# A change to a kernel

A Trainium2 kernel in raw Bass. Each change is traced through the code before it is run; then its result is given, and at the end why.

## The inputs

From the reference program:

~~~python
kernel_name = 'mk_adaln_d1_jaxref_r8_2cc42c'
~~~

The reference program's inputs, by name, type and shape:

~~~text
L0_attn_x: float32 [4, 512, 128]
L0_attn_Wq: float32 [128, 128]
L0_attn_bq: float32 [128]
L0_attn_Wk: float32 [128, 128]
L0_attn_bk: float32 [128]
L0_attn_Wv: float32 [128, 128]
L0_attn_bv: float32 [128]
L0_attn_Wo: float32 [128, 128]
L0_attn_bo: float32 [128]
L0_ffn_Wm: float32 [128, 128]
L0_ffn_bm: float32 [128]
L0_ffn_expert_emb: float32 [16, 16]
L0_ffn_W1: float32 [16, 16, 64]
L0_ffn_b1: float32 [16, 64]
L0_ffn_W2: float32 [16, 64, 16]
L0_ffn_b2: float32 [16, 16]
L0_ffn_Wo: float32 [128, 128]
L0_ffn_bo: float32 [128]
L0_c: float32 [4, 128]
L0_wmod: float32 [128, 768]
~~~

## The kernel

This version passes the check below. Parts that the changes do not touch are left out, as marked.

~~~python
from contextlib import ExitStack
import numpy as np
import concourse.bass as bass
from concourse import mybir
ALU = mybir.AluOpType
ACT = mybir.ActivationFunctionType
AX = mybir.AxisListType
BF16 = mybir.dt.bfloat16
F32 = mybir.dt.float32
P = 128
NB, T, D = 4, 512, 128
TT = T // P
NH, HS = 16, 8
NR = HS // 2
NP = NH // 2
BLK = 64
NS = T // BLK
NG = 2
GP = NP // NG
VW = P // GP
FH, FD, NE, FI = 8, 16, 16, 64
NEP = NE // 2
HR = 32
# ... lines 24 to 26 left out
TAKEN = -3e38
BF16_ONES = float(np.array([0x3F803F80], np.uint32).view(np.float32)[0])
PARTS_L = (0, 0, 0, 1, 1, 2)
PARTS_R = (0, 1, 2, 0, 1, 0)
NC = len(PARTS_L)
SHIFT = 6
TROWS = NC * FD + 3
def columns(*widths):
    out, at = {}, 0
    for name, w in widths:
        out[name] = (at, at + w)
        at += w
    return out, at
A_COLS, A_W = columns(("we", P), ("wd", P), ("wv", D), ("cos", T), ("sin", T), ("be", 1), ("bd", 1),
# ... lines 41 to 47 stand in the diff
    (4, 0, GP, 2), (5, 0, GP, 2), (6, 0, GP, GP), (7, 0, GP, GP)]
# ... lines 49 to 55 stand in the diff
RING = 8
CONSUMED = NG * NS + 2 * len(STEPS)
GMS = 2 * FH
HALVES = 2 * len(STEPS)
MAXIMA = [[("max", g, u) for u in range(len(MAX_UNITS))] for g in range(NG)]
MAXIMA = MAXIMA[0] + MAXIMA[1][:6] + [("mT", 0)] + MAXIMA[1][6:] + [("mT", 1)]
CHUNKS = {}
for t in range(2, HALVES + 1):
# ... lines 64 to 76 stand in the diff
MISC_START["last"] = MISC_START["late"] + len(MISC["late"]) - MISC_N
assert MISC_N % 2 == 0
SOFT, EXPERT = NG * NU, len(STEPS) * EH
# ... lines 80 to 88 left out
def experts_at(b, last=False):
    if last:
        return UNITS * b + SOFT, CONSUMED * b + GROUPS["softmax"], "experts"
    return UNITS * b + 2 * SOFT, CONSUMED * b + 2 * GROUPS["softmax"], "softmax"
def weighted(n):
    hp, half = STEPS[n // 2]
# ... lines 95 to 97 left out
CREDIT = {
# ... lines 99 to 103 left out
def build(nc, x, pack_a, pack_b, w1_rows, shift_ones, out):
    with ExitStack() as ctx:
        def sb(name, shape, dt=F32):
            return ctx.enter_context(nc.sbuf_tensor(name, shape, dt))
        big = ctx.enter_context(nc.psum_tensor("big", [P, 4, T], F32))
        misc = ctx.enter_context(nc.psum_tensor("misc", [P, 2, T], F32))
        acc = ctx.enter_context(nc.psum_tensor("acc", [P, 2, T], F32))
        ca = sb("ca", [P, A_W])
        cb = sb("cb", [P, B_W])
        A = {k: ca[:, a:b] for k, (a, b) in A_COLS.items()}
        B = {k: cb[:, a:b] for k, (a, b) in B_COLS.items()}
# ... lines 115 to 118 left out
        tabled = sb("tabled", [P, 1])
# ... lines 120 to 128 left out
        wog = sb("wog", [P, D])
# ... lines 130 to 144 left out
        k_dense = sb("k_dense", [P, NP, T], BF16)
        qk_turned = [sb(f"qk_turned{j}", [P, BLK, NS], BF16) for j in range(3)]
        q_block = sb("q_block", [P, NP, 2, BLK * NS], BF16)
# ... lines 148 to 156 left out
        yT = sb("yT", [P, T])
        xb = sb("xb", [P, TT, D])
        x1 = sb("x1", [P, TT, D])
        x1b = sb("x1b", [P, TT, D])
        w1s = sb("w1s", [P, NE * FI], BF16)
        tf = sb("tf", [P, T])
        tp = [sb(f"tp{j}", [P, T], BF16) for j in range(3)]
        tstack = sb("tstack", [P, FH, T], BF16)
        lg = sb("lg", [P, TT * FH, NE])
        ex = sb("ex", [P, TT * FH, NE])
        first = sb("first", [P, TT * FH, NE])
        second = sb("second", [P, TT * FH, NE])
        top = sb("top", [P, TT * FH])
        tot = sb("tot", [P, TT * FH])
        rtot = sb("rtot", [P, TT * FH])
        wT = sb("wT", [P, T])
        gm = sb("gm", [P, GMS, T])
        combT = sb("combT", [P, 2, T])
# ... lines 175 to 181 stand in the diff
        w1f = gm[:, 4:6, :].rearrange("p a t -> p (a t)")
        w1p = gm[:, 6, :].bitcast(BF16)
        s = {n: ctx.enter_context(nc.semaphore(n)) for n in (
            "a_loaded", "b_loaded", "x0_loaded", "x_loaded", "w1_loaded", "ones_loaded",
            "zeroed", "cleared", "marks", "tabled", "shapes_ready", "exp_ready", "abs_ready", "sil_ready", "mod_ready",
            "gates_filled", "setup_link", "modb_ready", "w1_ready",
            "var_ready", "pow_ready", "xn_ready", "out_gates", "expert_gates", "xb_ready", "x1b_ready",
            "misc_filled", "misc_read", "ring_filled", "ring_read", "consumed", "acc_read",
# ... lines 190 to 199 stand in the diff
        def wait_bank_free(eng, here, name):
            eng.wait_ge(s["misc_read"], here[1] * MISC_N + use_of(here, name) + 1)
        def wait_filled(eng, here, name):
            eng.wait_ge(s["misc_filled"], here[1] * MISC_N + use_of(here, name) + 1)
        def wait_read(eng, here, name):
            eng.wait_ge(s["misc_read"], here[1] * MISC_N + use_of(here, name) + 1 + CREDIT["misc_read"])
        def wait_stacked(eng, stack, b):
# ... lines 207 to 209 left out
            eng.wait_ge(s[name], b * STACKED[stack] + CREDIT[name])
# ... lines 211 to 235 left out
        def _(sp):
# ... lines 237 to 252 left out
            def dense(dst, parts, at, done, b=None):
                last = -1
                for c, j in sorted(enumerate(parts), key=lambda x: x[1]):
                    if b is not None and j != last:
                        wait_part("rope_link", ROPE_LINKS, 1, b, j)
                        last = j
                    r = SHIFT + 2 * NR * c
                    sp.dma_start(dst[r:r + 2 * NR, :, :], qk[j][at:at + 64, :]).then_inc(s[done], 16)
            def stack_k(b):
                dense(k_dense, PARTS_R, 64, "k_dense_stacked", b)
            def stack_q_block(b):
                sp.wait_ge(s["qk_turned"], 3 * b + 3)
                for c, a in Q_BLOCKS[1]:
                    block_diagonal(sp, q_block, c, a, PARTS_L[c], 0, "q_block1")
            def stack_q(b, turn=None):
                wait_softmax_over(sp, b, turn)
                dense(q_dense, PARTS_L, 0, "q_dense_stacked")
            def stack_shift(b):
                for g in range(NG):
                    sp.wait_ge(s["nm_ready"], b * NG + g + 1 + CREDIT["nm_ready"])
# ... lines 273 to 277 left out
            def stack_tokens(b):
                last = -1
                for c, j in enumerate(PARTS_L):
# ... lines 281 to 290 stand in the diff
                    sp.dma_start(gm[:, n, :], src).then_inc(w_spread[n], 16)
# ... lines 292 to 298 stand in the diff
            stack_q_block(0)
            stack_q(0)
# ... lines 301 to 305 left out
            for b in range(NB - 2):
                here = ("loop", b)
                stack_k(b + 2)
                stack_tokens(b)
                stack_q_block(b + 2)
                spread_weights(here)
# ... lines 312 to 321 stand in the diff
            for t in (later_key, earlier_query, ident, identb):
                pool.memset(t[:, :], 0.0)
# ... lines 324 to 338 left out
            pool.memset(q_block[:].rearrange("r p a t -> r (p a t)").bitcast(F32), 0.0).then_inc(s["zeroed"], 1)
# ... lines 340 to 358 left out
            def rsqrt(n, norm):
                pool.wait_ge(s["var_ready"], n + 1)
                pool.tensor_tensor(rpow[:, norm, :], var[:, norm, :], minus_half[:, :], ALU.pow).then_inc(s["pow_ready"], 1)
            def fold_out(b, here=None):
                if here:
                    wait_read(pool, here, "ao")
                ready = s["out_gates"]
                pool.tensor_tensor(wog[:, :], B["woT"], gate[:, 0, b, :], ALU.mult).then_inc(ready, 1)
                pool.tensor_tensor(bog[:, :], B["bout"], gate[:, 0, b, :], ALU.mult).then_inc(ready, 1)
                pool.wait_ge(ready, 2 * b + 2)
                pool.tensor_tensor(xb[:, :, :], xs[:, b, :, :],
                                   bog[:, :].unsqueeze(1).to_broadcast([P, TT, D]), ALU.add).then_inc(s["xb_ready"], 1)
            def fold_experts(here):
                b = here[1]
                pool.wait_ge(s["misc_read"], b * MISC_N + MISC_START[here[0]] + CREDIT["misc_read"])
                ready = s["expert_gates"]
                pool.tensor_tensor(bofg[:, :], B["bof"], gate[:, 1, b, :], ALU.mult).then_inc(ready, 1)
                for k in range(2):
                    pool.tensor_tensor(wofg[:, k, :], wof[:, k, :], gate[:, 1, b, :], ALU.mult).then_inc(ready, 1)
            def add_bias(here):
                b = here[1]
                wait_read(pool, here, "ao")
# ... lines 381 to 387 stand in the diff
                    pool.wait_ge(s["gm_ready1"], b * (GMS // 2) + n // 2 + GMS // 2)
                    wait_taken(pool, b, n)
# ... lines 390 to 395 stand in the diff
            pool.wait_ge(s["ones_loaded"], 16)
            stack_k(0)
# ... lines 398 to 407 left out
            for b in range(NB - 2):
# ... lines 409 to 416 left out
                experts_out(b, K_BLOCKS)
            here = ("late", NB - 2)
            fold_experts(here)
# ... lines 420 to 429 stand in the diff
            act.sem_inc(s["biased"], CREDIT["biased"])
            act.wait_ge(s["a_loaded"], 16)
            act.activation(sil[:, 0, :], A["cT"], ACT.Exp, scale=-1.0).then_inc(s["exp_ready"], 1)
# ... lines 433 to 436 left out
            def transform(kind, phase, u, src, dst, func, scale):
                act.wait_ge(s["ring_filled"], phase[0] + u + 1)
                wait_slot_free(act, kind, phase, u)
                act.activation(dst, src, func, scale=scale).then_inc(s["ring_read"], 1)
# ... lines 441 to 447 left out
            def softmax(phase, between):
                for u in range(SOFT):
                    if u in between:
                        between[u]()
                    blk, _, n, per = SCORE_UNITS[u % NU]
                    w = per * (T - BLK * blk)
                    src = big[:, 2 * (u % 2):2 * (u % 2) + n // per, 0:w]
                    dst = ring[:, u % RING, 0:w * (n // per)].rearrange("p (k w) -> p k w", w=w)
                    transform("softmax", phase, u, src, dst, ACT.Exp, SCALE)
            def take_sums(phase):
                for g in range(NG):
                    wait_consumed(act, phase, NS * g + NS - 1)
# ... lines 460 to 466 stand in the diff
                _, half = weighted(n)
                wait_consumed(act, phase, n)
# ... lines 469 to 478 stand in the diff
                    n = u // 2 - 2
                    if b < SHARED and u % 2 and n > 0 and n % 2:
# ... lines 481 to 488 stand in the diff
            softmax(softmax_at(0), {TURN_AT: lambda: turn(1)})
            take_sums(softmax_at(0))
# ... lines 491 to 501 stand in the diff
            for n in ("misc_read", "nm_ready", "gm_ready0"):
                dve.sem_inc(s[n], CREDIT[n])
            def links(name, per, b, part=0, parts=1):
                done = [part * (per // parts)]
                def link(ins):
                    done[0] += 1
# ... lines 508 to 513 stand in the diff
                dve.memset(t[:].rearrange("r p t -> r (p t)").bitcast(F32), 0.0).then_inc(s["cleared"], 1)
            link(dve.memset(vals[:].rearrange("q p s w -> q (p s w)"), 0.0))
            dve.wait_ge(s["exp_ready"], 1)
            link(dve.tensor_scalar(sil[:, 1, :], sil[:, 0, :], 1.0, None, ALU.add))
            link(dve.reciprocal(sil[:, 0, :], sil[:, 1, :]))
            link(dve.tensor_tensor(sil[:, 2, :], sil[:, 0, :], A["cT"], ALU.mult))
            dve.tensor_copy(silb, sil[:, 2, :].unsqueeze(2).to_broadcast([P, NB, P])).then_inc(s["sil_ready"], 1)
# ... lines 521 to 547 left out
            def statistics(src, b, n, norm, link):
                dve.tensor_copy(modb[:, norm, :], mod[:, :, b]).then_inc(s["modb_ready"], 1)
                for t in range(TT):
                    ins = dve.bn_stats(stats[:, norm, t, :], src[:, t, :])
                link(ins)
                _, mean_e, dev_e, _, mean_o, dev_o = (stats[:, norm, :, k] for k in range(6))
                link(dve.tensor_tensor(rtmp[:, norm, :], mean_e, mean_o, ALU.subtract))
                dve.tensor_tensor(mean[:, norm, :], mean_e, mean_o, ALU.add)
                link(dve.scalar_tensor_tensor(out=var[:, norm, :], in0=dev_e, scalar=EPS * D, in1=dev_o,
                                              op0=ALU.add, op1=ALU.add))
                dve.tensor_scalar(mean[:, norm, :], mean[:, norm, :], 0.5, None, ALU.mult)
                link(dve.scalar_tensor_tensor(out=rtmp[:, norm, :], in0=rtmp[:, norm, :], scalar=0.25, in1=rtmp[:, norm, :],
                                              op0=ALU.mult, op1=ALU.mult))
                dve.scalar_tensor_tensor(out=var[:, norm, :], in0=var[:, norm, :], scalar=1.0 / D, in1=rtmp[:, norm, :],
                                         op0=ALU.mult, op1=ALU.add).then_inc(s["var_ready"], 1)
            def normalise(src, n, norm, link):
                dve.wait_ge(s["var_ready"], n + 1)
                dve.wait_ge(s["pow_ready"], n + 1)
                link(dve.tensor_tensor(rtmp[:, norm, :], rpow[:, norm, :], rpow[:, norm, :], ALU.mult))
                link(dve.scalar_tensor_tensor(out=rtmp[:, norm, :], in0=rtmp[:, norm, :], scalar=-0.5, in1=var[:, norm, :],
                                              op0=ALU.mult, op1=ALU.mult))
                link(dve.scalar_tensor_tensor(out=rstd[:, norm, :], in0=rtmp[:, norm, :], scalar=1.5, in1=rpow[:, norm, :],
                                              op0=ALU.add, op1=ALU.mult))
                for t in range(TT):
                    ins = dve.tensor_scalar(xn[:, t, :], src[:, t, :], mean[:, norm, t:t + 1], rstd[:, norm, t:t + 1],
                                            ALU.subtract, ALU.mult)
                ins.then_inc(s["xn_ready"], 1)
            def modulate(norm, dst, here, unit, n):
                scale, shift = modb[:, norm, 3 * norm + 1:3 * norm + 2], modb[:, norm, 3 * norm:3 * norm + 1]
                dve.wait_ge(s["modb_ready"], n + 1)
                wait_filled(dve, here, unit)
                dve.tensor_scalar(dst[:, :], bank(here, unit), scale, shift, ALU.mult, ALU.add).then_inc(s["misc_read"], 1)
# ... lines 580 to 611 left out
            def maximum(here, g, u):
# ... lines 613 to 616 left out
                src = bank(here, unit)[:, 0:n * w].rearrange("p (n w) -> p n w", w=w)
                dve.tensor_reduce(mx[:, g, k:k + n, blk], src, AX.X, ALU.max).then_inc(s["misc_read"], 1)
# ... lines 619 to 624 left out
            def shift(here, b, g):
# ... lines 626 to 628 left out
                dve.wait_ge(shift_stacked[g], 96 * b + CREDIT["shift_stacked0"])
                src = bank(here, unit)[0:GP * NS, 0:P]
                link(dve.tensor_scalar(nm[:, g, 0, :], src, -1.0, None, ALU.mult))
                dve.scalar_tensor_tensor(out=nmr[:, :], in0=src, scalar=-1.0, in1=nm[:, g, 0, :],
                                         op0=ALU.mult, op1=ALU.subtract).then_inc(s["misc_read"], 1)
                wait_read(dve, here, unit)
                link(dve.tensor_copy(nm[:, g, 1, :], nmr[:, :]))
                dve.tensor_tensor(nm[:, g, 2, :], nmr[:, :], nm[:, g, 1, :], ALU.subtract).then_inc(s["nm_ready"], 1)
            def divide(here, m, g):
# ... lines 638 to 642 left out
                link(dve.reciprocal(rden[:, g], rows[:, :, :, HS]))
                dve.tensor_tensor(y[:, :, g], rows[:, :, :, 0:HS].rearrange("p (t k) a d -> p t k a d", k=GP),
                                  rden[:, g].rearrange("p (t k) a -> p t k a", k=GP).unsqueeze(4)
                                  .to_broadcast([P, TT, GP, 2, HS]),
# ... lines 647 to 655 stand in the diff
                wait_read(dve, here, "ao")
            def tokens(here):
                b = here[1]
                link = links("split_link", SPLIT_LINKS, b)
                wait_filled(dve, here, "tT")
                dve.tensor_scalar(tf[:, :], bank(here, "tT"), B["bm"], None, ALU.add).then_inc(s["misc_read"], 1)
# ... lines 662 to 702 stand in the diff
                    dve.wait_ge(w_spread[k], 16 * here[1] + 16)
                dve.tensor_copy(wT[:, :], bank(here, "wT")).then_inc(s["misc_read"], 1)
# ... lines 705 to 711 stand in the diff
                        _, half = weighted(n)
                        wait_consumed(dve, phase, n)
                        dve.wait_ge(w_spread[n], 16 * b + 32)
                        dve.scalar_tensor_tensor(out=gm[:, n, :], in0=acc[:, n % 2, :], scalar=B["b2"][:, half:half + 1],
                                                 in1=gm[:, n, :], op0=ALU.add, op1=ALU.mult)\
                           .then_inc(s[f"gm_ready{n % 2}"], 1)
                    if n + 2 == CB0_AT:
# ... lines 719 to 728 stand in the diff
            here = ("first", 0)
            dve.wait_ge(s["x0_loaded"], 16)
            norm_link = links("ln_link", LN_LINKS, 0)
# ... lines 732 to 740 left out
            norm_link = links("ln_link", LN_LINKS, 1)
# ... lines 742 to 750 left out
            for b in range(NB - 2):
                here = ("loop", b)
                turn_output(here)
                norm_link = links("ln_link", 2 * LN_LINKS, b + 1)
# ... lines 755 to 765 left out
                take_weights(here)
                divide(here, b + 1, 1)
                values(here, b + 2, b)
# ... lines 769 to 774 stand in the diff
            normalise(x1, 2 * NB - 2, 1, norm_link)
            modulate(1, hT2, here, "x1T", 2 * NB - 2)
            tokens(here)
            route(here)
# ... lines 779 to 796 stand in the diff
                return pe.matmul(dst, lhsT, rhs, start=start, stop=stop)
            pe.wait_ge(s["a_loaded"], 16)
            pe.wait_ge(s["sil_ready"], 1)
            for k in range(6):
                ins = matmul(big[:, 0, NB * k:NB * k + NB], A["wmod"][:, D * k:D * k + D], sil[:, 2, :])
            ins.then_inc(s["mod_ready"], 1)
            for k, at in enumerate((2, 5)):
                for b in range(NB):
                    ins = matmul(big[:, 1 + k, D * b:D * b + D], silb[:, b, :], A["wmod"][:, D * at:D * at + D])
            ins.then_inc(s["gates_filled"], 1)
            pe.wait_ge(s["shapes_ready"], 7)
            def filled(ins):
                ins.then_inc(s["misc_filled"], 1)
            def transposed(here, unit, tiles):
                wait_bank_free(pe, here, unit)
                for t, src in enumerate(tiles):
                    ins = pe.transpose(bank(here, unit)[0:P, P * t:P * t + P], src, ident[:, :])
# ... lines 814 to 822 left out
            def values(here):
                for k in range(2):
                    unit = f"v{k}"
                    wait_bank_free(pe, here, unit)
                    for j in range(4):
                        at = BLK * (4 * k + j)
# ... lines 829 to 865 left out
            def weigh(m, phase, g, blk):
# ... lines 867 to 872 left out
                for k in range(GP):
                    u = next(x for x in units if SCORE_UNITS[x][1] <= k < SCORE_UNITS[x][1] + SCORE_UNITS[x][2])
                    at = (k - SCORE_UNITS[u][1]) * w
                    ins = matmul(acc[VW * k:VW * k + VW, g, BLK * blk:T], vals[:, GP * g + k, blk, :],
# ... lines 877 to 888 left out
            def softmax(m, phase, between):
                late = []
                for g in range(NG):
                    if g:
                        pe.wait_ge(shift_stacked[g], 96 * (m + 1) + CREDIT["shift_stacked0"])
# ... lines 894 to 903 left out
            def turn_output(here):
                transposed(here, "yT", [y[:, t].rearrange("p g k a d -> p (g k a d)") for t in range(TT)])
            def project_out(here):
                wait_bank_free(pe, here, "ao")
# ... lines 908 to 914 stand in the diff
                transposed(here, "x1T", [xn[:, t, :] for t in range(TT)])
            def tokens(here):
                wait_bank_free(pe, here, "tT")
                wait_read(pe, here, "x1T")
                filled(matmul(bank(here, "tT"), B["wm"], hT2[:, :]))
            def logits(here):
                wait_bank_free(pe, here, "lg")
                wait_read(pe, here, "tT")
                for t in range(TT):
                    ins = matmul(bank(here, "lg")[:, P * t:P * t + P], tf[:, P * t:P * t + P], B["emb"])
                filled(ins)
# ... lines 926 to 938 stand in the diff
                u0 = EH * step
                n = 2 * step + k
                pe.wait_ge(s["ring_read"], phase[0] + u0 + EH + CREDIT["ring_read"])
                pe.wait_ge(s["acc_read"], sums_read)
                wait_taken(pe, b, n - 2)
                for e in range(EH):
                    ins = matmul(acc[HR * e:HR * e + HR, n % 2, :], w2[:, EH * half + e, :],
                                 ring[:, (u0 + e) % RING, T * k:T * k + T])
                ins.then_inc(s["consumed"], 1)
            def combine(here, k):
                dst = bank(here, f"cb{k}")
                wait_bank_free(pe, here, f"cb{k}")
                for n in range(2):
                    wait_weighted(pe, here[1], GMS // 2 * (k + 1) - 2 + n)
                for half in range(2):
                    for h in range(4):
                        n = GMS // 2 * k + 4 * (h // 2) + 2 * half + h % 2
# ... lines 956 to 979 stand in the diff
                        if ahead:
                            values(here)
                            wait_stacked(pe, "k_dense", b + 3)
# ... lines 983 to 996 stand in the diff
                for t in range(TT):
                    for k in range(2):
                        ins = matmul(bank(here, "fo")[:, D * t:D * t + D], combT[:, k, P * t:P * t + P], wofg[:, k, :],
                                     start=(k == 0), stop=(k == 1))
                filled(ins)
# ... lines 1002 to 1023 left out
            for b in range(NB - 2):
# ... lines 1025 to 1030 left out
                experts(here, experts_at(b), NG * b + 2 * NG, ahead=True, next_sums=b + 1)
            here = ("late", NB - 2)
            turn_output(here)
# ... lines 1034 to 1047 stand in the diff
        return np.asarray(v, f).reshape(-1, 1)
    def rows(v, n=P):
        return np.broadcast_to(np.asarray(v, f).reshape(1, -1), (n, np.size(v)))
# ... lines 1051 to 1075 left out
    part = np.array([j for j in PARTS_R for _ in range(FD)] + [0, 1, 2])
# ... lines 1077 to 1109 left out
~~~

## The check

Each version is built for the chip and then run in the instruction-level simulator with its race detector on. The run must end, and the outputs must be finite and agree with the reference within bounds. A version can fail by a data race, a semaphore race, a deadlock, NaN or inf, wrong values, a read of memory that it has not written, or a refusal by the build. The simulator fills memory that was never written with NaN and refuses most reads of bytes that still belong to an earlier tile.

## Change 1, to the kernel above

~~~diff
--- before.py
+++ after.py
@@ -41,7 +41,7 @@
                       ("cT", NB), ("wmod", 6 * D), ("bv", D))
 B_COLS, B_W = columns(("woT", D), ("bout", D), ("wm", D), ("bm", 1), ("emb", D), ("w2", NEP * HR),
                       ("b2", 2), ("wof", 2 * D), ("bof", D), ("sum", HR), ("first", NE), ("keep", 2))
-LN_LINKS, ROPE_LINKS, SHIFT_LINKS, NORM_LINKS, SPLIT_LINKS, ROUTE_LINKS = 7, 4, 4, 2, 3, 14
+LN_LINKS, ROPE_LINKS, SHIFT_LINKS, NORM_LINKS, SPLIT_LINKS, ROUTE_LINKS = 7, 4, 4, 2, 3, (0, 5, 10, 14)
 MAX_UNITS = [(s, k, n) for s in reversed(range(NS))
              for n in [min(GP, T // (BLK * (s + 1)))] for k in range(0, GP, n)]
 SCORE_UNITS = [(s, 2 * k, 2, 1) for s in range(4) for k in range(2)] + [
@@ -49,7 +49,7 @@
 NU = len(SCORE_UNITS)
 TURN_AT, ROUTE_AT = 16, 20
 EARLY = 4
-SHARED = NB - 2
+SHARED = NB - 1
 STEPS = [(hp, half) for hp in range(FH // 2) for half in range(2)]
 EH = NEP // 2
 UNITS = NG * NU + len(STEPS) * EH
@@ -64,13 +64,18 @@
     CHUNKS[t] = MAXIMA[(len(MAXIMA) - 1) * (t - 2) // (HALVES - 1):(len(MAXIMA) - 1) * (t - 1) // (HALVES - 1)]
 CHUNKS[HALVES + 1] = MAXIMA[-1:]
 CB0_AT = HALVES // 2 + 4
+TAIL_AT = {"yT": 3, "ao": 5, "x1T": 9, "tT": 10, "lg": 11, "cb0": CB0_AT}
+TAIL_ROUTE_AT = 30
 PREPARE = ["xT", "ue", "uo"]
 MISC = {"first": PREPARE + ["v0", "v1"] + MAXIMA,
         "second": PREPARE + [("oT", 0), ("oT", 1), "v0", "v1"] + MAXIMA,
         "loop": ["yT", "ao"] + PREPARE + ["x1T", "tT", "lg", ("oT", 0), "wT", ("oT", 1), "v0", "v1"]
                 + [use for t in range(2, HALVES + 2) for use in ["cb0"] * (t == CB0_AT) + CHUNKS[t]] + ["cb1", "fo"],
-        "late": ["yT", "ao", "x1T", "tT", "lg", ("oT", 0), "wT", ("oT", 1), "cb0", "cb1", "fo"],
-        "last": ["yT", "ao", "x1T", "tT", "lg", "wT", "cb0", "cb1", "fo"]}
+        "late": ["yT", "ao", "x1T", "tT", "lg", ("oT", 0), "wT", ("oT", 1)]
+                + [("tail", use) for _, use in sorted((at, use) for use, at in TAIL_AT.items())]
+                + ["cb1", ("tail", "wT"), "fo"],
+        "last": ["cb0", "cb1", "fo"]}
+MISC["late"] = [use if use != ("tail", "cb0") else "cb0" for use in MISC["late"]]
 MISC_N = len(MISC["loop"])
 MISC_START = {"first": 0, "second": len(MISC["first"]), "loop": len(MISC["first"]) + len(MISC["second"])}
 MISC_START["late"] = MISC_START["loop"]
@@ -175,7 +180,11 @@
         sums = [osb, yT]
         biased = [osb[:, :], yT[:, :]]
         hT2 = rot
-        osum = lg[:, :, :].rearrange("p (t h) e -> p t (h e)", t=TT)
+        freed = q_block[:].rearrange("r p a t -> r (p a t)").bitcast(F32)
+        yT_of = [yT[:, :]] * (NB - 1) + [freed[:, 0:T]]
+        lg_of = [lg[:, :, :]] * (NB - 1) + [freed[:, T:2 * T].rearrange("p (n e) -> p n e", e=NE)]
+        osum_of = [t.rearrange("p (t h) e -> p t (h e)", t=TT) for t in lg_of]
+        tstack_of = [tstack[:, :, :]] * (NB - 1) + [k_dense[:, :, :]]
         gsign = gm[:, 0, :].rearrange("p (b d) -> p b d", b=NB)
         gabs = [gm[:, 1 + k, :].rearrange("p (b d) -> p b d", b=NB) for k in range(2)]
         silb = gm[:, 3, :].rearrange("p (b d) -> p b d", b=NB)
@@ -190,10 +199,12 @@
             "qk_ready", "qk_turned", "k_dense_stacked", "q_block0_stacked", "q_block1_stacked", "q_dense_stacked", "k_block_stacked", "nm_ready",
             "shift_stacked0", "shift_stacked1", "tp_ready", "t_stacked", "ex_ready", "w_ready",
             "gm_ready0", "gm_ready1", "biased", "stored", "ln_link", "rope_link", "shift_link", "norm_link", "split_link",
-            "route_link")}
+            "route_link", "tail_ones")}
         w_spread = [ctx.enter_context(nc.semaphore(f"w_spread{k}")) for k in range(GMS)]
         shift_stacked = [s["shift_stacked0"], s["shift_stacked1"]]
         def use_of(here, name):
+            if here[0] == "tail":
+                return MISC_START["late"] + MISC["late"].index(("tail", name)) - MISC_N
             return MISC_START[here[0]] + MISC[here[0]].index(name)
         def bank(here, name):
             return misc[:, use_of(here, name) % 2, :]
@@ -281,10 +292,10 @@
                     if j != last:
                         wait_part("split_link", SPLIT_LINKS, 0, b, j)
                         last = j
-                    sp.dma_start(tstack[FD * c:FD * c + FD, :, :], tp[j][:, :]).then_inc(s["t_stacked"], 16)
-            def spread_weights(here):
+                    sp.dma_start(tstack_of[b][FD * c:FD * c + FD, :, :], tp[j][:, :]).then_inc(s["t_stacked"], 16)
+            def spread_weights(here, slots=range(GMS)):
                 wait_read(sp, here, "wT")
-                for n in range(GMS):
+                for n in slots:
                     h, half = weighted(n)
                     r = 32 * (h // 2) + 2 * (h % 2) + half
                     src = wT[r:r + 29:4, :].unsqueeze(1).to_broadcast([NE // 2, FD, T])
@@ -292,7 +303,7 @@
             def store(here):
                 wait_read(sp, here, "fo")
                 ov = out.rearrange("b (t p) d -> b p t d", p=P)
-                sp.dma_start(ov[here[1]], osum).then_inc(s["stored"], 16)
+                sp.dma_start(ov[here[1]], osum_of[here[1]]).then_inc(s["stored"], 16)
             sp.wait_ge(s["cleared"], 2)
             stack_k(0)
             sp.wait_ge(s["zeroed"], 2)
@@ -312,10 +323,17 @@
                 stack_q(b + 2, b)
                 stack_shift(b + 2)
                 store(here)
-            for here in (("late", NB - 2), ("last", NB - 1)):
-                stack_tokens(here[1])
-                spread_weights(here)
-                store(here)
+            here, tail = ("late", NB - 2), ("tail", NB - 1)
+            stack_tokens(NB - 2)
+            spread_weights(here)
+            sp.wait_ge(s["tail_ones"], 1)
+            stack_tokens(NB - 1)
+            wait_filled(sp, here, "cb0")
+            spread_weights(tail, range(GMS // 2))
+            wait_filled(sp, here, "cb1")
+            spread_weights(tail, range(GMS // 2, GMS))
+            store(here)
+            store(("last", NB - 1))
             sp.wait_ge(s["stored"], 16 * NB + CREDIT["stored"])
         @block.gpsimd
         def _(pool):
@@ -381,7 +399,7 @@
                 pool.wait_ge(s["expert_gates"], 3 * b + 1)
                 pool.tensor_tensor(x1b[:, :, :], x1[:, :, :],
                                    bofg[:, :].unsqueeze(1).to_broadcast([P, TT, D]), ALU.add).then_inc(s["x1b_ready"], 1)
-            def experts_out(b, blocks=()):
+            def experts_out(b, blocks=(), between={}):
                 blocks = list(blocks)
                 for n in range(1, GMS, 2):
                     pool.wait_ge(w_spread[n], 16 * b + 32)
@@ -390,6 +408,8 @@
                     pool.tensor_tensor(gm[:, n, :], biased[n // 2 % 2], gm[:, n, :], ALU.mult).then_inc(s["gm_ready1"], 1)
                     k_blocks(blocks[:2])
                     del blocks[:2]
+                    if n in between:
+                        between[n]()
             pool.sem_inc(s["gm_ready1"], CREDIT["gm_ready1"])
             rsqrt(0, 0)
             stack_q(0)
@@ -420,10 +440,9 @@
             rsqrt(2 * NB - 2, 1)
             fold_out(NB - 1, here)
             add_bias(here)
-            here = ("last", NB - 1)
-            fold_experts(here)
-            rsqrt(2 * NB - 1, 1)
-            add_bias(here)
+            experts_out(NB - 2, between={5: lambda: rsqrt(2 * NB - 1, 1)})
+            fold_experts(("last", NB - 1))
+            add_bias(("tail", NB - 1))
         @block.scalar
         def _(act):
             act.sem_inc(s["ring_read"], CREDIT["ring_read"])
@@ -460,7 +479,7 @@
                     act.copy(sums[g][:, :], acc[:, g, :]).then_inc(s["acc_read"], 1)
             def route(here):
                 wait_read(act, here, "lg")
-                act.activation(ex[:, :, :], lg[:, :, :], ACT.Exp).then_inc(s["ex_ready"], 1)
+                act.activation(ex[:, :, :], lg_of[here[1]], ACT.Exp).then_inc(s["ex_ready"], 1)
             def load_table(func):
                 act.activation(tabled[:, 0:1], minus_half[:, 0:1], func).then_inc(s["tabled"], 1)
             def add_bias(b, phase, n):
@@ -469,10 +488,10 @@
                 wait_weighted(act, b, n - 4)
                 act.activation(biased[n // 2 % 2], acc[:, 1, :], ACT.Identity,
                                bias=B["b2"][:, half:half + 1]).then_inc(s["biased"], 1)
-            def experts(b, phase):
-                act.wait_ge(s["tabled"], 2 * b + 1)
-                load_table(ACT.Gelu)
+            def experts(b, phase, between={}):
                 for u in range(EXPERT):
+                    if u in between:
+                        between[u]()
                     src = big[:, 2 * (u % 2):2 * (u % 2) + 2, :]
                     dst = ring[:, u % RING, :].rearrange("p (k w) -> p k w", k=2)
                     transform("experts", phase, u, src, dst, ACT.Gelu, 1.0)
@@ -481,8 +500,13 @@
                         add_bias(b, phase, n)
                 if b < SHARED:
                     add_bias(b, phase, GMS - 1)
-                act.wait_ge(s["tabled"], 2 * b + 2)
-                load_table(ACT.Exp)
+            def change_table(k, func):
+                act.wait_ge(s["tabled"], k)
+                load_table(func)
+            def tail_route():
+                change_table(2 * NB - 2, ACT.Exp)
+                route(("tail", NB - 1))
+                change_table(2 * NB - 1, ACT.Gelu)
             act.wait_ge(s["shapes_ready"], 1)
             load_table(ACT.Exp)
             turn(0)
@@ -491,11 +515,13 @@
             for b in range(NB - 2):
                 softmax(softmax_at(None, b), {TURN_AT: lambda: turn(b + 2), ROUTE_AT: lambda: route(("loop", b))})
                 take_sums(softmax_at(None, b))
+                change_table(2 * b + 1, ACT.Gelu)
                 experts(b, experts_at(b))
+                change_table(2 * b + 2, ACT.Exp)
             softmax(softmax_at(NB - 1), {ROUTE_AT: lambda: route(("late", NB - 2))})
             take_sums(softmax_at(NB - 1))
-            experts(NB - 2, experts_at(NB - 2))
-            route(("last", NB - 1))
+            change_table(2 * NB - 3, ACT.Gelu)
+            experts(NB - 2, experts_at(NB - 2), {TAIL_ROUTE_AT: tail_route})
             experts(NB - 1, experts_at(NB - 1, last=True))
         @block.vector
         def _(dve):
@@ -508,6 +534,14 @@
                     assert done[0] <= (part + 1) * (per // parts)
                     ins.then_inc(s[name], 1)
                     dve.wait_ge(s[name], b * per + done[0])
+                return link
+            def route_links(b, part):
+                done = [ROUTE_LINKS[part]]
+                def link(ins):
+                    done[0] += 1
+                    assert done[0] <= ROUTE_LINKS[part + 1]
+                    ins.then_inc(s["route_link"], 1)
+                    dve.wait_ge(s["route_link"], b * ROUTE_LINKS[-1] + done[0])
                 return link
             link = links("setup_link", 100, 0)
             for t in (k_dense, q_dense):
@@ -647,9 +681,11 @@
                                   ALU.mult).then_inc(s["misc_read"], 1)
             def turn_output(here):
                 wait_filled(dve, here, "yT")
-                dve.tensor_copy(yT[:, :], bank(here, "yT")).then_inc(s["misc_read"], 1)
+                dve.tensor_copy(yT_of[here[1]], bank(here, "yT")).then_inc(s["misc_read"], 1)
             def residual(here):
                 dve.wait_ge(s["xb_ready"], here[1] + 1)
+                if here[1]:
+                    dve.wait_ge(s["x1b_ready"], here[1])
                 wait_filled(dve, here, "ao")
                 dve.tensor_tensor(x1[:].rearrange("p t d -> p (t d)"), bank(here, "ao"),
                                   xb[:].rearrange("p t d -> p (t d)"), ALU.add).then_inc(s["misc_read"], 1)
@@ -662,41 +698,47 @@
                 wait_read(dve, here, "tT")
                 dve.wait_ge(s["t_stacked"], 16 * NC * b + CREDIT["t_stacked"])
                 cut(tf[:, :], tp, link, "tp_ready")
-            def route(here):
-                b = here[1]
-                link = links("route_link", ROUTE_LINKS, b)
-                n = TT * FH
+            def route(here, parts=(0, 1, 2)):
+                b, n = here[1], TT * FH
+                lg = lg_of[b]
                 def wide(t):
                     return t[:, :].unsqueeze(2).to_broadcast([P, n, NE])
                 order = B["first"].unsqueeze(1).to_broadcast([P, n, NE])
-                wait_filled(dve, here, "lg")
                 src = bank(here, "lg").rearrange("p (n e) -> p n e", e=NE)
-                link(dve.tensor_reduce(top[:, :], src, AX.X, ALU.max))
-                dve.wait_ge(s["stored"], 16 * b + CREDIT["stored"])
-                dve.tensor_tensor(lg[:, :, :], src, wide(top), ALU.subtract).then_inc(s["misc_read"], 1)
-                wait_read(dve, here, "lg")
-                link(dve.scalar_tensor_tensor(out=first[:, :, :], in0=lg[:, :, :], scalar=0.0, in1=order,
-                                              op0=ALU.is_equal, op1=ALU.mult))
-                link(dve.tensor_reduce(top[:, :], first[:, :, :], AX.X, ALU.max))
-                link(dve.tensor_tensor(first[:, :, :], first[:, :, :], wide(top), ALU.is_equal))
-                link(dve.scalar_tensor_tensor(out=second[:, :, :], in0=first[:, :, :], scalar=TAKEN,
-                                              in1=lg[:, :, :], op0=ALU.mult, op1=ALU.add))
-                link(dve.tensor_reduce(top[:, :], second[:, :, :], AX.X, ALU.max))
-                link(dve.tensor_tensor(second[:, :, :], second[:, :, :], wide(top), ALU.is_equal))
-                link(dve.tensor_tensor(second[:, :, :], second[:, :, :], order, ALU.mult))
-                link(dve.tensor_reduce(top[:, :], second[:, :, :], AX.X, ALU.max))
-                link(dve.tensor_tensor(second[:, :, :], second[:, :, :], wide(top), ALU.is_equal))
-                link(dve.tensor_tensor(first[:, :, :], first[:, :, :], second[:, :, :], ALU.add))
-                dve.wait_ge(s["ex_ready"], b + 1)
-                link(dve.tensor_reduce(tot[:, :], ex[:, :, :], AX.X, ALU.add))
-                link(dve.reciprocal(rtot[:, :], tot[:, :]))
-                link(dve.tensor_tensor(first[:, :, :], first[:, :, :], ex[:, :, :], ALU.mult))
-                scattered = second[:, :, :].rearrange("p (q g) c -> p q (g c)", g=2)
-                scattered = scattered.rearrange("p q (e r f) -> p q r f e", r=2, f=2)
-                for r in range(2):
-                    ins = dve.tensor_tensor(scattered[:, :, r], first[:, r::2, :].rearrange("p q (f e) -> p q f e", f=2),
-                                      rtot[:, r::2].unsqueeze(2).unsqueeze(3).to_broadcast([P, n // 2, 2, NE // 2]), ALU.mult)
-                ins.then_inc(s["w_ready"], 1)
+                if 0 in parts:
+                    link = route_links(b, 0)
+                    wait_filled(dve, here, "lg")
+                    link(dve.tensor_reduce(top[:, :], src, AX.X, ALU.max))
+                    if here[0] != "tail":
+                        dve.wait_ge(s["stored"], 16 * b + CREDIT["stored"])
+                    dve.tensor_tensor(lg, src, wide(top), ALU.subtract).then_inc(s["misc_read"], 1)
+                    wait_read(dve, here, "lg")
+                    link(dve.scalar_tensor_tensor(out=first[:, :, :], in0=lg, scalar=0.0, in1=order,
+                                                  op0=ALU.is_equal, op1=ALU.mult))
+                    link(dve.tensor_reduce(top[:, :], first[:, :, :], AX.X, ALU.max))
+                    link(dve.tensor_tensor(first[:, :, :], first[:, :, :], wide(top), ALU.is_equal))
+                    link(dve.scalar_tensor_tensor(out=second[:, :, :], in0=first[:, :, :], scalar=TAKEN,
+                                                  in1=lg, op0=ALU.mult, op1=ALU.add))
+                if 1 in parts:
+                    link = route_links(b, 1)
+                    link(dve.tensor_reduce(top[:, :], second[:, :, :], AX.X, ALU.max))
+                    link(dve.tensor_tensor(second[:, :, :], second[:, :, :], wide(top), ALU.is_equal))
+                    link(dve.tensor_tensor(second[:, :, :], second[:, :, :], order, ALU.mult))
+                    link(dve.tensor_reduce(top[:, :], second[:, :, :], AX.X, ALU.max))
+                    link(dve.tensor_tensor(second[:, :, :], second[:, :, :], wide(top), ALU.is_equal))
+                if 2 in parts:
+                    link = route_links(b, 2)
+                    link(dve.tensor_tensor(first[:, :, :], first[:, :, :], second[:, :, :], ALU.add))
+                    dve.wait_ge(s["ex_ready"], b + 1)
+                    link(dve.tensor_reduce(tot[:, :], ex[:, :, :], AX.X, ALU.add))
+                    link(dve.reciprocal(rtot[:, :], tot[:, :]))
+                    link(dve.tensor_tensor(first[:, :, :], first[:, :, :], ex[:, :, :], ALU.mult))
+                    scattered = second[:, :, :].rearrange("p (q g) c -> p q (g c)", g=2)
+                    scattered = scattered.rearrange("p q (e r f) -> p q r f e", r=2, f=2)
+                    for r in range(2):
+                        ins = dve.tensor_tensor(scattered[:, :, r], first[:, r::2, :].rearrange("p q (f e) -> p q f e", f=2),
+                                          rtot[:, r::2].unsqueeze(2).unsqueeze(3).to_broadcast([P, n // 2, 2, NE // 2]), ALU.mult)
+                    ins.then_inc(s["w_ready"], 1)
             def take_weights(here):
                 wait_filled(dve, here, "wT")
                 for k in range(GMS):
@@ -705,7 +747,7 @@
             def comb(here, k):
                 wait_filled(dve, here, f"cb{k}")
                 dve.tensor_copy(combT[:, k, :], bank(here, f"cb{k}")).then_inc(s["misc_read"], 1)
-            def experts_out(here, phase, ahead=False):
+            def experts_out(here, phase, ahead=False, between={}):
                 b = here[1]
                 for n in range(GMS):
                     if n % 2 == 0 or b >= SHARED:
@@ -719,10 +761,14 @@
                         comb(here, 0)
                     if ahead:
                         maxima(here, b + 2, CHUNKS[n + 2])
+                    if n in between:
+                        between[n]()
                 comb(here, 1)
+                if GMS in between:
+                    between[GMS]()
                 dve.wait_ge(s["x1b_ready"], b + 1)
                 wait_filled(dve, here, "fo")
-                dve.tensor_tensor(lg[:].rearrange("p n e -> p (n e)"), bank(here, "fo"),
+                dve.tensor_tensor(lg_of[b].rearrange("p n e -> p (n e)"), bank(here, "fo"),
                                   x1b[:].rearrange("p t d -> p (t d)"), ALU.add).then_inc(s["misc_read"], 1)
             for k in range(GMS):
                 dve.sem_inc(w_spread[k], 16)
@@ -769,6 +815,7 @@
                 experts_out(here, experts_at(b), ahead=True)
             here = ("late", NB - 2)
             turn_output(here)
+            dve.memset(k_dense[96:P].rearrange("r h t -> r (h t)").bitcast(F32), BF16_ONES).then_inc(s["tail_ones"], 1)
             residual(here)
             norm_link = links("ln_link", LN_LINKS, 2 * NB - 2)
             statistics(x1, NB - 2, 2 * NB - 2, 1, norm_link)
@@ -779,18 +826,19 @@
             divide(here, NB - 1, 0)
             take_weights(here)
             divide(here, NB - 1, 1)
-            experts_out(here, experts_at(NB - 2))
-            here = ("last", NB - 1)
-            turn_output(here)
-            residual(here)
+            tail = ("tail", NB - 1)
             norm_link = links("ln_link", LN_LINKS, 2 * NB - 1)
-            statistics(x1, NB - 1, 2 * NB - 1, 1, norm_link)
-            normalise(x1, 2 * NB - 1, 1, norm_link)
-            modulate(1, hT2, here, "x1T", 2 * NB - 1)
-            tokens(here)
-            route(here)
-            take_weights(here)
-            experts_out(here, experts_at(NB - 1, last=True))
+            def tail_residual():
+                residual(tail)
+                statistics(x1, NB - 1, 2 * NB - 1, 1, norm_link)
+            def tail_tokens():
+                modulate(1, hT2, tail, "x1T", 2 * NB - 1)
+                tokens(tail)
+            experts_out(here, experts_at(NB - 2), between={
+                0: lambda: turn_output(tail), 2: tail_residual, 5: lambda: normalise(x1, 2 * NB - 1, 1, norm_link),
+                7: tail_tokens, 9: lambda: route(tail, [0]), 11: lambda: route(tail, [1]),
+                13: lambda: route(tail, [2]), GMS: lambda: take_weights(tail)})
+            experts_out(("last", NB - 1), experts_at(NB - 1, last=True))
         @block.tensor
         def _(pe):
             def matmul(dst, lhsT, rhs, start=True, stop=True):
@@ -908,7 +956,7 @@
                 wait_read(pe, here, "yT")
                 pe.wait_ge(s["out_gates"], 2 * here[1] + 2)
                 for t in range(TT):
-                    ins = matmul(bank(here, "ao")[:, D * t:D * t + D], yT[:, P * t:P * t + P], wog[:, :])
+                    ins = matmul(bank(here, "ao")[:, D * t:D * t + D], yT_of[here[1]][:, P * t:P * t + P], wog[:, :])
                 filled(ins)
             def turn_residual(here, n):
                 pe.wait_ge(s["xn_ready"], n + 1)
@@ -926,13 +974,13 @@
             def routed(here):
                 pe.wait_ge(s["w_ready"], here[1] + 1)
                 transposed(here, "wT", [second[:, FH * t:FH * t + FH, :].rearrange("p h e -> p (h e)") for t in range(TT)])
-            def hidden(phase, step, e):
+            def hidden(b, phase, step, e):
                 hp, half = STEPS[step]
                 u = EH * step + e
                 pe.wait_ge(s["ring_read"], phase[0] + u + 1)
                 at = 2 * FI * (EH * half + e)
                 for k in range(2):
-                    ins = matmul(big[:, 2 * (u % 2) + k, :], w1s[:, at:at + 2 * FI], tstack[:, 2 * hp + k, :])
+                    ins = matmul(big[:, 2 * (u % 2) + k, :], w1s[:, at:at + 2 * FI], tstack_of[b][:, 2 * hp + k, :])
                 ins.then_inc(s["ring_filled"], 1)
             def outputs(b, phase, sums_read, step, k):
                 hp, half = STEPS[step]
@@ -956,24 +1004,29 @@
                         ins = matmul(dst[HR * h:HR * h + HR, :], B["sum"], gm[:, n, :],
                                      start=(half == 0), stop=(half == 1))
                 filled(ins)
-            def experts(here, phase, sums_read, ahead=False, next_sums=None):
+            def wait_tokens(b):
+                pe.wait_ge(s["t_stacked"], 16 * NC * (b + 1) + CREDIT["t_stacked"])
+            def experts(here, phase, sums_read, ahead=False, next_sums=None, begun=0, between={}, before_fo=()):
                 b = here[1]
-                pe.wait_ge(s["t_stacked"], 16 * NC * (b + 1) + CREDIT["t_stacked"])
-                for t in range(HALVES + 2):
+                if not begun:
+                    wait_tokens(b)
+                for t in range(begun, HALVES + 2):
                     step, k = t // 2, t % 2
                     units = CHUNKS[t - 1] if t >= 3 and ahead else []
                     if step < len(STEPS):
-                        hidden(phase, step, 2 * k)
+                        hidden(b, phase, step, 2 * k)
                     maxima(here, units[:1])
                     if step < len(STEPS):
-                        hidden(phase, step, 2 * k + 1)
+                        hidden(b, phase, step, 2 * k + 1)
                     maxima(here, units[1:2])
                     if t >= 3:
                         outputs(b, phase, sums_read, step - 1, k)
                     maxima(here, units[2:])
                     if t == 0 and next_sums is not None:
                         sums_out(here, next_sums, 0)
-                    if t == 2:
+                    if t == 2 and begun:
+                        outputs(b, phase, sums_read, 0, 0)
+                    elif t == 2:
                         routed(here)
                         if next_sums is not None:
                             sums_out(here, next_sums, 1)
@@ -983,14 +1036,20 @@
                             wait_stacked(pe, "q_block0", b + 3)
                             wait_stacked(pe, "q_block1", b + 3)
                         outputs(b, phase, sums_read, 0, 0)
+                    if t in between:
+                        between[t]()
                     if t == CB0_AT:
                         combine(here, 0)
+                if before_fo:
+                    before_fo[0]()
                 if ahead:
                     maxima(here, CHUNKS[HALVES + 1])
                     early_scores(b + 2, softmax_at(None, b + 1), 0)
                 combine(here, 1)
                 if ahead:
                     early_scores(b + 2, softmax_at(None, b + 1), 1)
+                if before_fo:
+                    before_fo[1]()
                 wait_bank_free(pe, here, "fo")
                 pe.wait_ge(s["expert_gates"], 3 * b + 3)
                 wait_read(pe, here, "cb1")
@@ -1034,14 +1093,23 @@
             softmax(NB - 1, softmax_at(NB - 1), {
                 (0, 0): lambda: project_out(here), (0, 5): lambda: turn_residual(here, 2 * NB - 2),
                 (1, 0): lambda: tokens(here), (1, 1): lambda: logits(here)})
-            experts(here, experts_at(NB - 2), NG * NB, next_sums=NB - 1)
-            here = ("last", NB - 1)
-            turn_output(here)
-            project_out(here)
-            turn_residual(here, 2 * NB - 1)
-            tokens(here)
-            logits(here)
-            experts(here, experts_at(NB - 1, last=True), NG * NB)
+            tail, last = ("tail", NB - 1), experts_at(NB - 1, last=True)
+            def tail_output():
+                wait_read(pe, here, ("oT", 1))
+                turn_output(tail)
+            def tail_begin():
+                wait_tokens(NB - 1)
+                for e in range(2):
+                    hidden(NB - 1, last, 0, e)
+            def tail_go_on():
+                for e in range(2, EH):
+                    hidden(NB - 1, last, 0, e)
+                routed(tail)
+            experts(here, experts_at(NB - 2), NG * NB, next_sums=NB - 1, between={
+                TAIL_AT["yT"]: tail_output, TAIL_AT["ao"]: lambda: project_out(tail),
+                TAIL_AT["x1T"]: lambda: turn_residual(tail, 2 * NB - 1), TAIL_AT["tT"]: lambda: tokens(tail),
+                TAIL_AT["lg"]: lambda: logits(tail)}, before_fo=(tail_begin, tail_go_on))
+            experts(("last", NB - 1), last, NG * NB, begun=2)
 def lay_out(i):
     f = np.float32
     def col(v):
~~~

### Trace

1. Hunks in order.
   - `ROUTE_LINKS` becomes the tuple (0, 5, 10, 14).
   - `SHARED` goes from 2 to 3.
   - `TAIL_AT` and a merged `MISC["late"]`/`MISC["last"]` list reorder the misc PSUM banks.
   - `yT_of`, `lg_of`, `osum_of` and `tstack_of` place the last batch in `q_block` and `k_dense` bytes. `tail_ones` is a new semaphore, and `use_of` gains "tail".
   - SP: the tail order and split spreads.
   - Pool: `experts_out(NB - 2, between=...)`.
   - ACT: explicit table changes, with `tail_route` at unit 30.
   - DVE: a route in three parts, a `x1b_ready` wait, a memset of `k_dense[96:P]`, and tail work inside `experts_out`.
   - PE: `begun`, `between`, `before_fo`.

2. Misc numbering. HALVES is 16 and CB0_AT is 12. The late list is yT, ao, x1T, tT, lg, oT0, wT, oT1, then tail yT(3), ao(5), x1T(9), tT(10), lg(11), cb0(12), then cb1, tail wT, fo: 17 entries. Tail has b=3 and `use_of` subtracts `MISC_N`, so 3·MISC_N + use equals 2·MISC_N plus the late place. "last" starts at late + 17 − MISC_N, hence right after fo. PE fills in that order: between calls at t=3, 5, 9, 10, 11, cb0 at 12, `combine(here, 1)`, `routed(tail)` in `before_fo[1]`, fo. DVE reads yT after n=0, ao after 2, x1T and tT after 7, lg after 9, cb0 at n=10, then cb1, wT, fo. The two orders agree, and `MISC_N` even keeps the bank parity.

3. Can the interleaving deadlock? PE runs outputs n at t=n+2 and needs n−2 taken.
   - t=3 waits for oT1, read by DVE before `experts_out`; yT is filled. DVE after n=0 (PE t=2) copies it. PE t=5 then has yT and fills ao.
   - DVE after n=2 (PE t=4) takes ao and raises `var_ready` to 8. Pool does n=1, 3, 5 and then `rsqrt(7, 1)`; n=5 needs PE t=7, whose outputs need only n=3 taken by ACT.
   - PE t=8 needs n=4, done by DVE before it blocks in `normalise` after n=5. PE t=9 then gets `xn_ready`.
   - DVE after n=7 waits for x1T (t=9) and tT (t=10). PE t=10 needs n=6 taken, done.
   - t=11 fills lg, with tT read. DVE after n=9 reads it. PE t=12 needs n=8 taken, done, and its combine needs n=6 and 7 weighted, Pool's n=7 being free to run.
   
   No cycle up to here.

4. ACT at unit 30. PE issues u=30 at t=15, after lg at t=11. `wait_read(act, here, "lg")` needs DVE after n=9 only. DVE's part 2 after n=13 waits `ex_ready` 4, which comes from that route. PE t=16 needs `ring_read` through u=31, past the route. This closes. Table counts: 1 at start; the loops give 2, 3, 4, 5; `change_table(5, Gelu)` gives 6, `change_table(6, Exp)` 7, `change_table(7, Gelu)` 8. The last batch runs with Gelu active, and the Exp ran with Exp active.

5. `before_fo`. `tail_begin` issues last units 0 and 1. The late phase starts at 2·UNITS + 2·SOFT and has 32 units, so it ends at 3·UNITS + SOFT, the start of last: contiguous. `tail_go_on` needs units 0 and 1 read by ACT. ACT gets there after `add_bias(…, GMS - 1)`, whose consumed n=15 was issued at t=17. `begun=2` resumes at t=2 with u=4, 5 and issues `outputs(…, 0, 0)`: all units are covered once. DVE's `take_weights(tail)` comes before its fo read, matching PE.

6. Do the `k_dense` ones collide with score reads? The memset stands after DVE's late `turn_output`, while PE may be in `softmax(NB - 1)`. The score matmul lines are left out. What is printed: in the `ahead` branch PE waits for `k_dense`, `q_block0` and `q_block1` of batch b+3 ahead of the maxima units, and a separate `k_blocks` and `q_dense` exist beside them. That pairs `q_block` with `k_dense` for the maxima, leaving `k_block` with `q_dense` for scores. The maxima of batch 3 are issued in loop b=1, before PE fills late yT, which DVE waits for. The Trainium skill's TensorE page says matmuls complete in program order, so that fill orders the reads. On this reading the memset, the token DMAs and the writes to `freed` are all later. The operands themselves are left out, so some risk remains.

7. Contents of the `k_dense` token stack. Six DMAs cover rows 0 to 95 (FD=16 each); rows 96 to 127 hold ones from `BF16_ONES`. SP waits `tail_ones` before issuing, and PE waits for all of `t_stacked` before `hidden`. Every row is written and finite. Shapes match: NP = FH = 8, T = 512. Rows past TROWS = 99 depend on `w1s` rows that are left out.

8. `freed` holds 8·2·512 bf16 = 4096 fp32 per partition; 0:512 is yT and 512:1024 is lg, disjoint. `biased[1]` is the old `yT`, so sharing batch 2 with ACT no longer meets the tail's yT. `lg_of[3]` differs from the batch 2 output, so skipping the `stored` wait for the tail is sound.

9. Route parts. Part 0 links five, part 1 five, part 2 four, matching 5, 10, 14. Each part's last link waits before DVE goes on. Part 0 overwrites `second` after lg tail is filled, which follows `routed(late)` on PE. ACT overwrites `ex` after the lg read, which follows DVE's batch 2 use.

10. Reused gm, wT, x1, x1b.
   - SP waits for cb0 filled before slots 0 to 7 and cb1 filled before 8 to 15: combine k reads exactly 8k to 8k+7.
   - `wT` is rewritten after `w_spread` reaches 64, the credit 16 plus three spreads.
   - `residual(tail)` waits `x1b_ready` 3, so Pool's read of x1 is over.
   - Pool's `add_bias(tail)` overwrites x1b after `fold_experts(("last", …))` has waited for every late misc read, fo included.

11. `gm_ready1` changes hands from Pool to DVE at b=3. PE's `combine(late, 1)` waits for Pool's n=15 before any b=3 output, and DVE needs `consumed`, so the increments are ordered. `wait_taken` is left out. It handled the change of hands at b=2 with the same constant.

12. `ln_link`: statistics uses four links and normalise three, seven in all, even though separated. Operands are ordinary DVE, ACT and PE ones in SBUF or PSUM; the `k_dense[96:P]` start is element-aligned and a quadrant start.

13. No fault was found. The riskiest new access is the memset of `k_dense[96:P]` beside the last softmax. It closes by `wait_filled(dve, here, "yT")` after the batch 3 maxima, provided scores do not read `k_dense`. The forecast is a pass, with a race on `k_dense` as the main alternative.

Verdict before the run: it passes the check (chance of passing: 84 in 100).

### Result

The version passed the check. It also gave the right result on a Trainium2 chip.

## Why change 1 passed

A near version failed with a data race:

~~~text
RaceCondition: Single-core race (core 0)
WRITE(y) without proper synchronization with prior op READ(y) which is PE instruction #1654, but this WRITE is only synchronized with PE instructions through #1641.
Prior Instruction I-5056 :  PE Matmult wait:S[misc_read]>=237 out=[dt.float32@misc_set:[[1024, 128], [1, 128]]] in=[dt.float32@ident_set:[[128, 128], [1, 128]], dt.float32@y_set:[[512, 128], [1, 128]]] start_tensor_calc=True stop_tensor_calc=True is_transpose=True tile_size=(128, 128) tile_position=(0, 0) 
[cut]
~~~

From that version to this one:

~~~diff
--- before.py
+++ after.py
@@ -1095,4 +1095,7 @@
                 (1, 0): lambda: tokens(here), (1, 1): lambda: logits(here)})
             tail, last = ("tail", NB - 1), experts_at(NB - 1, last=True)
+            def tail_output():
+                wait_read(pe, here, ("oT", 1))
+                turn_output(tail)
             def tail_begin():
                 wait_tokens(NB - 1)
@@ -1104,5 +1107,5 @@
                 routed(tail)
             experts(here, experts_at(NB - 2), NG * NB, next_sums=NB - 1, between={
-                TAIL_AT["yT"]: lambda: turn_output(tail), TAIL_AT["ao"]: lambda: project_out(tail),
+                TAIL_AT["yT"]: tail_output, TAIL_AT["ao"]: lambda: project_out(tail),
                 TAIL_AT["x1T"]: lambda: turn_residual(tail, 2 * NB - 1), TAIL_AT["tT"]: lambda: tokens(tail),
                 TAIL_AT["lg"]: lambda: logits(tail)}, before_fo=(tail_begin, tail_go_on))
~~~

The delicate place is `y`. DVE's `divide(here, NB - 1, 1)` writes `y[:, :, g]` for g=1, and PE's tail "yT" transposes now read `y` at t=3, in the middle of the late experts.

By the code, the bank wait alone does not order that. The "late" list puts wT, ("oT", 1) and tail yT in a row over two alternating banks, so `wait_bank_free` for tail yT requires only that wT was read. Here `MISC_N` is 62 and `MISC_START["late"]` is 104, so the place is 228 + 8 and the wait is 237, the value in the near version's message (`S[misc_read]>=237`).

The divide's `misc_read` increment rides on the instruction that writes `y`. `wait_read(pe, here, ("oT", 1))` waits for that increment, taking the credit as 2, so the wait is 238. The near version lacked this line. Its message reports a WRITE(y) that knows PE only through #1641, against a transpose read at #1654; by the printed lines the write is the g=1 divide, left unordered with the early read, since the g=0 divide stands before the wT read that 237 already covers.

In the kernel before the change, `turn_output(here)` for the last batch followed all of `experts`, which waits for cb1 to be read, after both divides on DVE.

The trace in hindsight. The forecast was right. Step 3 comes nearest: it notes that "t=3 waits for oT1, read by DVE before `experts_out`", but uses this only against deadlock. It never asks who writes `y` before the tail transposes, and step 13 names another access as the riskiest. A detail of step 6 is false: the `b + 3` in `wait_stacked(pe, "k_dense", b + 3)` is a count of stacked batches, so PE waits there for batch b+2, the one `stack_k(b + 2)` stacks, and no batch b+3 exists at b=1. The 17 late entries, table counts 1 to 8, 5+5+4 route links and the `w_spread` value 64 all recount. Step 6 rested on left-out score and maxima lines and guessed which stacks they read; step 7 rested on left-out rows of `w1s`; step 11 on the left-out `wait_taken`. The pass settles those doubts for the simulator, and the chip gave the right result as well.

To carry over. When a consumer moves ahead between other uses of a two-bank ring, check that it waits for the producer of its source buffer: a wait that frees the destination bank covers only the use two places earlier.
